# A change to a kernel

A Trainium2 kernel in raw Bass for eight cores. Each change is traced through the code before it is run; then its result is given, and at the end why.

## The inputs

From the reference program:

~~~python
kernel_name = 'mk_seq_preln_d1_jaxref_1024_931f25'
def setup_inputs(seed: int = 0):
    np.random.seed(seed)
    _w = jnp.asarray
    def _L0_attn_setup():
        import jax, jax.numpy as jnp
        import numpy as np
        from jax.scipy.linalg import solve_triangular
        B, T, D = (4, 8192, 1024)
        HEAD_DIM = 128
        CHUNK = 64
        key = jax.random.key(seed)
        ks = jax.random.split(key, 8)
        H = D // HEAD_DIM
        x = jax.random.normal(ks[0], (B, T, D), dtype=jnp.float32)
        W_write = jax.random.normal(ks[1], (D, D), dtype=jnp.float32) * 0.02
        W_gate = jax.random.normal(ks[2], (H, D), dtype=jnp.float32) * 0.02
        W_out = jax.random.normal(ks[3], (D, D), dtype=jnp.float32) * 0.02
        W_beta = jax.random.normal(ks[4], (H, D), dtype=jnp.float32) * 0.02
        W_alpha = jax.random.normal(ks[5], (H, D), dtype=jnp.float32) * 0.02
        u = jax.random.uniform(ks[6], (H,), dtype=jnp.float32)
        dt = jnp.exp(u * (jnp.log(jnp.float32(0.1)) - jnp.log(jnp.float32(0.001))) + jnp.log(jnp.float32(0.001)))
        dt_bias = dt + jnp.log(-jnp.expm1(-dt))
        A_log = jnp.log(jax.random.uniform(ks[7], (H,), dtype=jnp.float32, minval=0.001, maxval=16.0))
        return {'x': x, 'W_write': W_write, 'W_gate': W_gate, 'W_out': W_out, 'W_beta': W_beta, 'W_alpha': W_alpha, 'dt_bias': dt_bias, 'A_log': A_log}
    _L0_attn_in = _L0_attn_setup()
    def _L0_ffn_setup():
        import jax, jax.numpy as jnp
        import numpy as np
        NUM_EXPERTS = 4
        key = jax.random.key(seed)
        ks = jax.random.split(key, 8)
        B, L, H = (8, 2048, 1024)
        F = 4 * H
        s = 0.02
        x = jax.random.normal(ks[0], (B, L, H), dtype=jnp.float32)
        Wr = jax.random.normal(ks[1], (H, NUM_EXPERTS), dtype=jnp.float32) * s
        br = jnp.zeros((NUM_EXPERTS,), dtype=jnp.float32)
        We1 = jax.random.normal(ks[2], (NUM_EXPERTS, H, F), dtype=jnp.float32) * s
        be1 = jnp.zeros((NUM_EXPERTS, F), dtype=jnp.float32)
        We2 = jax.random.normal(ks[3], (NUM_EXPERTS, F, H), dtype=jnp.float32) * s
        be2 = jnp.zeros((NUM_EXPERTS, H), dtype=jnp.float32)
        return {'x': x, 'Wr': Wr, 'br': br, 'We1': We1, 'be1': be1, 'We2': We2, 'be2': be2}
    _L0_ffn_in = _L0_ffn_setup()
    _d = {
        "L0_attn_x": _L0_attn_in["x"],
        "L0_attn_W_write": _L0_attn_in["W_write"],
        "L0_attn_W_gate": _L0_attn_in["W_gate"],
        "L0_attn_W_out": _L0_attn_in["W_out"],
        "L0_attn_W_beta": _L0_attn_in["W_beta"],
        "L0_attn_W_alpha": _L0_attn_in["W_alpha"],
        "L0_attn_dt_bias": _L0_attn_in["dt_bias"],
        "L0_attn_A_log": _L0_attn_in["A_log"],
        "L0_ffn_Wr": _L0_ffn_in["Wr"],
        "L0_ffn_br": _L0_ffn_in["br"],
        "L0_ffn_We1": _L0_ffn_in["We1"],
        "L0_ffn_be1": _L0_ffn_in["be1"],
        "L0_ffn_We2": _L0_ffn_in["We2"],
        "L0_ffn_be2": _L0_ffn_in["be2"],
    }
    _x0 = _d["L0_attn_x"]
    _d["L0_attn_x"] = jax.random.normal(jax.random.fold_in(jax.random.key(seed), 1), (8, 2048, 1024), dtype=_x0.dtype)
    del _x0
    return _d
~~~

## The kernel

This version passes the check below. Parts that the changes do not touch are left out, as marked.

~~~python
from contextlib import ExitStack
import numpy as np
import concourse.bass as bass
import concourse.mybir as mybir
from concourse.bass_utils import run_bass_kernel_spmd
F32 = mybir.dt.float32
BF16 = mybir.dt.bfloat16
I32 = mybir.dt.int32
U16 = mybir.dt.uint16
AF = mybir.ActivationFunctionType
ALU = mybir.AluOpType
AX = mybir.AxisListType
D = 1024
H = 8
KC = 8
NE = 4
FG = 8
NT = 19
NSTG = 8
def host_constants():
    c = {}
    c["c_ident"] = np.eye(128, dtype=np.float32)
# ... lines 23 to 54 left out
def build_nc(T):
    NCH = T // 128
    nc = bass.Bass("TRN2", target_bir_lowering=False)
    dr = {}
    def din(name, shape):
        dr[name] = nc.dram_tensor(name, list(shape), F32, kind="ExternalInput").ap()
# ... lines 61 to 68 left out
    out_d = nc.dram_tensor("out", [T, D], F32, kind="ExternalOutput").ap()
    xr_d = nc.dram_tensor("xr_s", [T + 1, 1040], U16, kind="Internal").ap()
    x2_d = nc.dram_tensor("x2_s", [T, D], F32, kind="Internal").ap()
    x2n_d = nc.dram_tensor("x2n_s", [T, D], BF16, kind="Internal").ap()
    be1_d = nc.dram_tensor("be1_s", [8, 4096], BF16, kind="Internal").ap()
    be2_d = nc.dram_tensor("be2_s", [8, 1024], BF16, kind="Internal").ap()
    with ExitStack() as st:
        def sem(name):
            return st.enter_context(nc.semaphore(name))
        w1 = [st.enter_context(nc.sbuf_tensor("w1_%d" % i, [128, NE * 512], BF16)).ap() for i in range(8)]
        w2 = [st.enter_context(nc.sbuf_tensor("w2_%d" % i, [128, NE * 512], BF16)).ap() for i in range(8)]
        ww, wo = [w[:, 0:1024] for w in w2], [w[:, 1024:2048] for w in w2]
        ABYTES = 147200
        arena = st.enter_context(nc.sbuf_tensor("arena", [128, ABYTES // 4], F32)).ap()
# ... lines 83 to 85 left out
        def take(cols, dt=F32):
            a = pos[0]
            pos[0] = a + (cols * size[dt] + 3) // 4 * 4
            assert pos[0] <= ABYTES, pos[0]
            return views[dt][:, a // size[dt]: a // size[dt] + cols]
        def take3(a, b, dt=F32):
            return take(a * b, dt).rearrange("p (a b) -> p a b", a=a)
        identb = take(128, BF16)
        lg = take3(NCH, 4)
# ... lines 95 to 125 left out
        wg = take3(KC, 24, BF16)
        upto, after, ones = take(128), take(128), take(128)
        mask = take3(2, 128)
        wr = take3(4, 1024)
        br, csum = take(4), take(4)
        bias24, nexpa = take(24), take(8)
        up20 = take(1)
# ... lines 133 to 142 left out
        mv = take3(4, 2)
# ... lines 144 to 147 left out
        nsp = take3(2, 24)
        dcy = take3(2, 8)
# ... lines 150 to 152 left out
        EM = take(H * 256).rearrange("p (h a i) -> p h a i", h=H, a=2)
        kk, qq, qe = take3(H, 128, BF16), take3(H, 128, BF16), take3(H, 128, BF16)
        ken, kdw = take3(2, 1024, BF16), take3(2, 1024, BF16)
        KQ = take(H * 256, BF16).rearrange("p (h a i) -> p h a i", h=H, a=2)
        qeT = take(2 * 1024, BF16).rearrange("p (b h i) -> p b h i", b=2, h=H)
        PA = take(2 * H * 256, BF16).rearrange("p (b h a i) -> p b h a i", b=2, h=H, a=2)
# ... lines 159 to 165 left out
        x2 = take(1024)
        x2n = take(1024, BF16)
        junk = take(1024, BF16)
        sb6 = take3(2, 6)
        q2, l2 = take(1), take(1)
        st2 = take3(2, 1)
        lgr = take(8)
# ... lines 173 to 178 left out
        pk = [st.enter_context(nc.psum_tensor("bank%d" % i, [128, 512], F32)).ap() for i in range(8)]
# ... lines 180 to 185 left out
        def place(ring, *name):
            b = step["all"] % 8
            step["all"] += 1
            unit[name] = (b, turns[b])
            turns[b] += 1
            return unit[name]
        def is_full(*name):
            b, j = unit[name]
            return filled[b], j + 1
        def is_out(*name):
            b, j = unit[name]
            return emptied[b], j + 1
        d_c, d_w, d_bl, d_bs, d_z = sem("d_c"), sem("d_w"), sem("d_bl"), sem("d_bs"), sem("d_z")
        d_x = [sem("d_x0"), sem("d_x1")]
        d_re = [sem("d_re0"), sem("d_re1")]
        d_sh = [sem("d_sh0"), sem("d_sh1")]
        d_xr, d_x2, d_x2n = sem("d_xr"), sem("d_x2"), sem("d_x2n")
        d_w1, d_w2, d_be1, d_be2 = sem("d_w1"), sem("d_w2"), sem("d_be1"), sem("d_be2")
        d_xg = [sem("d_xg%d" % i) for i in range(NSTG)]
        d_yg, d_rc, d_out = sem("d_yg"), sem("d_rc"), sem("d_out")
        v_set, v_be, v_q9, v_z, v_g, v_dec = (sem("v_set"), sem("v_be"), sem("v_q9"), sem("v_z"),
                                              sem("v_g"), sem("v_dec"))
        v_xln, v_sta, v_x2n = sem("v_xln"), sem("v_sta"), sem("v_x2n")
        v_ln2, v_rt = sem("v_ln2"), sem("v_rt")
        v_oh, v_op, v_idx = sem("v_oh"), sem("v_op"), sem("v_idx")
        a_set, a_rn, a_ln, a_gb, a_r2 = sem("a_set"), sem("a_rn"), sem("a_ln"), sem("a_gb"), sem("a_r2")
        a_ee = sem("a_ee")
        g_set, g_sd, g_dt, g_kq, g_sb, g_xres = (sem("g_set"), sem("g_sd"), sem("g_dt"), sem("g_kq"),
                                                 sem("g_sb"), sem("g_xres"))
        g_em, g_qe, g_ken, g_r1, g_kdw, g_sc = (sem("g_em"), sem("g_qe"), sem("g_ken"), sem("g_r1"),
                                                sem("g_kdw"), sem("g_sc"))
        def col(t, n=128):
            return t[:, :, None].broadcast_to([t.shape[0], t.shape[1], n])
        def prog_sync(e):
            e.dma_start(be_f[:, 0:128], dr["be1"]).then_inc(d_bl, 16)
            e.dma_start(be_f[:, 128:160], dr["be2"]).then_inc(d_bl, 16)
            e.dma_start(xb[:, 0], dr["x"][0:128]).then_inc(d_x[0], 16)
            for t, n in ((upto, "c_upto"), (after, "c_after"), (ones, "c_ones"),
                         (mask.rearrange("p a i -> p (a i)"), "c_mask"), (br, "brR"),
                         (bias24, "bias24"), (nexpa, "alg"), (wr.rearrange("p e d -> p (e d)"), "wrR")):
                e.dma_start(t, dr[n]).then_inc(d_c, 16)
            e.dma_start(up20, dr["c_up20"]).then_inc(d_c, 16)
            e.wait_ge(v_be, 1)
            e.dma_start(be1_d[0:4].rearrange("r (a c) -> (r a) c", c=128), be_h[:, 0:128]).then_inc(d_bs, 16)
            e.dma_start(be1_d[4:8].rearrange("r (a c) -> (r a) c", c=128), be_l[:, 0:128]).then_inc(d_bs, 16)
            e.dma_start(be2_d[0:4].rearrange("r (a c) -> (r a) c", c=32), be_h[:, 128:160]).then_inc(d_bs, 16)
            e.dma_start(be2_d[4:8].rearrange("r (a c) -> (r a) c", c=32), be_l[:, 128:160]).then_inc(d_bs, 16)
            e.wait_ge(g_set, 1)
            e.dma_start(xr_d[0:1], Sb.rearrange("p b h i -> p (b h i)")[0:1, 0:1040].bitcast(U16)).then_inc(d_z, 16)
            e.wait_ge(d_z, 16)
            for it in range(-2, NCH + 2):
                a, o, c = it + 2, it - 1, it + 3
                if c < NCH:
                    if c >= 2:
                        e.wait_ge(v_xln, c - 1)
                    e.dma_start(xb[:, c % 2], dr["x"][c * 128:(c + 1) * 128]).then_inc(d_x[c % 2], 16)
                if 0 <= o < NCH:
                    if o >= 2:
                        e.wait_ge(*is_out("OP", o - 2, 1))
                    e.dma_start(xre[:, o % 2], dr["x"][o * 128:(o + 1) * 128]).then_inc(d_re[o % 2], 16)
                if a < NCH:
                    e.wait_ge(v_xln, a + 1)
                    e.dma_start(xr_d[a * 128 + 1:a * 128 + 129], xr[:, a % 2].bitcast(U16)).then_inc(d_xr, 16)
                    e.wait_ge(d_xr, 16 * (a + 1))
                    if a >= 2:
                        e.wait_ge(g_kdw, a - 1)
                    e.dma_start(xsh[:, a % 2].bitcast(U16), xr_d[a * 128:(a + 1) * 128]).then_inc(d_sh[a % 2], 16)
                if 0 <= o < NCH:
                    e.wait_ge(*is_out("OP", o, 0))
                    e.wait_ge(*is_out("OP", o, 1))
                    e.dma_start(x2_d[o * 128:(o + 1) * 128], x2).then_inc(d_x2, 16)
                r = it - 1
                if 0 <= r < NCH:
                    e.wait_ge(v_x2n, r + 1)
                    e.dma_start(x2n_d[r * 128:(r + 1) * 128], x2n).then_inc(d_x2n, 16)
            e.wait_ge(v_rt, NCH)
            e.dma_start(iota, dr["c_iota"]).then_inc(d_rc, 16)
            e.dma_start(cols, dr["c_cols"]).then_inc(d_rc, 16)
            e.wait_ge(v_idx, 1)
            e.wait_ge(d_bs, 64)
            e.dma_start(be2s[0:8], be2_d[:]).then_inc(d_be2, 16)
            for g in range(FG):
# ... lines 268 to 270 left out
        def pe_square(e, n, k, g):
            p, q = (k - 1) % 2, k % 2
            hs = range(4 * g, 4 * g + 4)
            if k == 1:
                e.wait_ge(*is_out("Q0", n))
            else:
                e.wait_ge(*is_out("Q", n, k - 1, g))
                if k == 2:
                    e.wait_ge(g_r1, n + 1)
                else:
                    e.wait_ge(*is_out("R", n, k - 1, g))
            def P(h):
                return PA[:, n % 2, h, 0] if k == 1 else Pk[:, p, h]
            def Q(h):
                return Q0[:, h] if k == 1 else Qk[:, p, h]
            def R(h):
                return R1[:, h] if k == 2 else Rk[:, p, h]
            if k <= 6:
                b, j = place("n", "Q", n, k, g)
                e.wait_ge(emptied[b], j)
                if 2 <= k:
                    e.wait_ge(*is_out("P", n, k - 1, g))
                for i, h in enumerate(hs):
                    m = e.matmul(pk[b][:, i * 128:(i + 1) * 128], P(h), Q(h), start=True, stop=True)
                m.then_inc(filled[b], 1)
            if k <= 5:
                b, j = place("n", "P", n, k, g)
                e.wait_ge(emptied[b], j)
                for i, h in enumerate(hs):
                    m = e.matmul(pk[b][:, i * 128:(i + 1) * 128], Q(h), P(h), start=True, stop=True)
                m.then_inc(filled[b], 1)
            if k >= 2:
                b, j = place("n", "R", n, k, g)
                e.wait_ge(emptied[b], j)
                for i, h in enumerate(hs):
                    m = e.matmul(pk[b][:, i * 128:(i + 1) * 128], Q(h), R(h), start=True, stop=True)
                m.then_inc(filled[b], 1)
        def pe_transposes(e, name, n, src):
            b, j = place("s", name, n)
            e.wait_ge(emptied[b], j)
            for h in range(8):
                m = e.transpose(pkb[b][:, h * 128:(h + 1) * 128], src(h), identb)
            m.then_inc(filled[b], 1)
        def pe_state(e, name, n, g, lhs, rhs, lhs2=None, rhs2=None):
            b, j = place("s", name, n, g)
            e.wait_ge(emptied[b], j)
            for i in range(4):
                h = 4 * g + i
                m = e.matmul(pk[b][:, i * 128:(i + 1) * 128], lhs(h), rhs(h), start=True, stop=lhs2 is None)
                if lhs2 is not None:
                    m = e.matmul(pk[b][:, i * 128:(i + 1) * 128], lhs2(h), rhs2(h), start=False, stop=True)
            m.then_inc(filled[b], 1)
        def pe_wide(e, name, n, half, lhs, w):
            b, j = place("s", name, n, half)
            e.wait_ge(emptied[b], j)
            for k in range(KC):
                m = e.matmul(pk[b][:, :], lhs(k), w[k][:, half * 512:(half + 1) * 512],
                             start=(k == 0), stop=(k == KC - 1))
            m.then_inc(filled[b], 1)
        def pe_gram(e, n, hp):
            b, j = place("s", "GA", n, hp)
            e.wait_ge(emptied[b], j)
            for i in range(2):
                h = 2 * hp + i
                m = e.matmul(pk[b][:, i * 256:(i + 1) * 256], KQ[:, h, 0], KQ[:, h].rearrange("p a i -> p (a i)"),
                             start=True, stop=True)
            m.then_inc(filled[b], 1)
        def prog_tensor(e):
            e.wait_ge(d_c, 16 * 9)
            e.wait_ge(g_set, 1)
            e.wait_ge(d_w, 16 * 18)
            for it in range(-2, NCH + 1):
                n, b_, d, a = it, it + 1, it - 1, it + 2
                okn, okb, okd, oka = 0 <= n < NCH, 0 <= b_ < NCH, 0 <= d < NCH, a < NCH
                dp, bp, ap = d % 2, b_ % 2, a % 2
                if okn:
                    pe_square(e, n, 1, 0)
                if okd:
# ... lines 349 to 352 left out
                    pe_state(e, "WT", d, 1, lambda h: ken[:, dp, h * 128:(h + 1) * 128], lambda h: Rk[:, 1, h])
                if okn:
                    pe_square(e, n, 1, 1)
                if okb:
                    e.wait_ge(v_dec, b_ + 1)
                    b, j = place("s", "DS", b_)
                    e.wait_ge(emptied[b], j)
                    e.matmul(pk[b][:, 0:8], upto, dcy[:, bp], start=True, stop=True)
                    e.matmul(pk[b][:, 8:16], after, dcy[:, bp], start=True, stop=True)
                    e.matmul(pk[b][:, 16:24], ones, dcy[:, bp], start=True, stop=True).then_inc(filled[b], 1)
                if okn:
                    pe_square(e, n, 2, 0)
                if okd:
                    e.wait_ge(*is_out("WT", d, 0))
                    if d:
                        e.wait_ge(g_sb, d)
                    pe_state(e, "U", d, 0, lambda h: Rk[:, 1, h], lambda h: vt[:, d % 3, h * 128:(h + 1) * 128],
                             lambda h: WT[:, h], lambda h: Sb[:, 1 - dp, h])
# ... lines 371 to 395 left out
                if okb:
                    e.wait_ge(g_dt, b_ + 1)
                    b, j = place("s", "E", b_, 0)
                    e.wait_ge(emptied[b], j)
# ... lines 400 to 420 left out
                if okb:
                    e.wait_ge(g_kq, b_ + 1)
                    pe_transposes(e, "K", b_, lambda h: kk[:, h])
                    pe_transposes(e, "QT", b_, lambda h: qq[:, h])
                if okn:
                    pe_square(e, n, 5, 1)
                if okd:
                    e.wait_ge(*is_out("OT", d, 0))
                    e.wait_ge(*is_out("OT", d, 1))
                    pe_wide(e, "OP", d, 0, lambda k: oT[:, k], wo)
                if okn:
                    pe_square(e, n, 6, 0)
                if okb:
                    e.wait_ge(*is_out("K", b_))
                    e.wait_ge(*is_out("QT", b_))
                    pe_gram(e, b_, 0)
                    pe_gram(e, b_, 1)
                if okd:
                    pe_wide(e, "OP", d, 1, lambda k: oT[:, k], wo)
                if okn:
                    pe_square(e, n, 6, 1)
                if okb:
                    pe_gram(e, b_, 2)
                    pe_gram(e, b_, 3)
                if oka:
                    pe_wide(e, "V", a, 0, lambda k: xT[:, k], ww)
                if okn:
                    pe_square(e, n, 7, 0)
                if okb:
                    e.wait_ge(g_qe, b_ + 1)
                    pe_transposes(e, "QE", b_, lambda h: qe[:, h])
# ... lines 452 to 474 left out
        def give_back(e, first, value):
            for a in list(nc.allocations)[first:]:
                e.free_register(type(value.val)(a.name, value.val.engine))
# ... lines 478 to 535 left out
        def act_out(e, dst, src, *name):
            b, j = unit[name]
            e.wait_ge(filled[b], j + 1)
            e.copy(dst, src(b)).then_inc(emptied[b], 1)
        def flat(b):
            return pk[b].rearrange("p (h i) -> p h i", i=128)
        def flatb(b):
            return pkb[b].rearrange("p (h i) -> p h i", i=128)
        def act_square(e, n, k):
            for g in range(2):
                hs = slice(4 * g, 4 * g + 4)
                if k <= 6:
                    act_out(e, Qk[:, k % 2, hs], flat, "Q", n, k, g)
                if k <= 5:
                    act_out(e, Pk[:, k % 2, hs], flat, "P", n, k, g)
        def prog_scalar(e):
            e.wait_ge(d_c, 16 * 9)
            e.activation(nexpa, nexpa, AF.Exp).then_inc(a_set, 1)
            for it in range(-2, NCH + 1):
                n, b_, d, a = it, it + 1, it - 1, it + 2
                okn, okb, okd, oka = 0 <= n < NCH, 0 <= b_ < NCH, 0 <= d < NCH, a < NCH
                r = it - 2
                if oka:
                    e.wait_ge(v_q9, a + 1)
                    e.activation(l9[:, a % 2], q9[:, a % 2], AF.Ln, scale=float(2.0 ** 40))
                    e.drain()
                    e.activation(sta[:, a, 0:1], l9[:, a % 2, 8:9], AF.Exp, scale=-0.5, bias=up20)
                    e.activation(xr[:, a % 2, 1024:1040].bitcast(F32), l9[:, a % 2, 0:8], AF.Exp, scale=-0.5,
                                 bias=up20).then_inc(a_rn, 1)
                if okn:
                    act_square(e, n, 1)
                if okd:
                    for g in range(2):
                        b, j = unit["WT", d, g]
                        e.wait_ge(filled[b], j + 1)
                        e.mul(WT[:, 4 * g:4 * g + 4], flat(b), -1.0).then_inc(emptied[b], 1)
                if okb:
                    b, j = unit["DS", b_]
                    e.wait_ge(filled[b], j + 1)
                    e.activation(ee[:, b_ % 3], pk[b][:, 0:24], AF.Exp).then_inc(emptied[b], 1)
                if okn:
                    act_square(e, n, 2)
                if okd:
                    act_out(e, uu[:, 0:4], flat, "U", d, 0)
                    act_out(e, uu[:, 4:8], flat, "U", d, 1)
                if okn:
                    act_square(e, n, 3)
                if okd:
                    act_out(e, oT[:, 0:4], flat, "OT", d, 0)
# ... lines 585 to 588 left out
                if okb:
                    b, j = unit["E", b_, 0]
                    e.wait_ge(filled[b], j + 1)
                    e.activation(dtE[:, 0:4], flat(b), AF.Exp).then_inc(emptied[b], 1)
                if okd:
                    act_out(e, oT[:, 4:8], flat, "OT", d, 1)
                if okb:
                    b, j = unit["E", b_, 1]
                    e.wait_ge(filled[b], j + 1)
                    e.activation(dtE[:, 4:8], flat(b), AF.Exp).then_inc(emptied[b], 1)
                if oka:
                    e.wait_ge(v_z, a + 1)
                    e.activation(ex[:, a % 2], ex[:, a % 2], AF.Exp, scale=-1.0)
                    e.drain()
                    e.activation(lnu[:, a % 2], ex[:, a % 2], AF.Ln, bias=1.0).then_inc(a_ln, 1)
                if okn:
                    act_square(e, n, 5)
                if oka:
                    e.wait_ge(v_g, a + 1)
                    e.activation(gb[:, a % 2, 0:8], nsp[:, a % 2, 0:8], AF.Exp)
                    e.activation(gb[:, a % 2, 8:16], nsp[:, a % 2, 8:16], AF.Exp, scale=0.5).then_inc(a_gb, 1)
                if okn:
                    act_square(e, n, 6)
                if okb:
                    act_out(e, qeT[:, b_ % 2], flatb, "QE", b_)
                    act_out(e, Q0, flatb, "Q0", b_)
                if okd:
                    e.wait_ge(v_ln2, d + 1)
                    e.activation(l2, q2, AF.Ln)
                    e.drain()
                    e.activation(st2[:, d % 2], l2, AF.Exp, scale=-0.5).then_inc(a_r2, 1)
            e.wait_ge(v_idx, 1)
            for g in range(FG):
                for s in range(NT):
# ... lines 623 to 626 left out
                    e.activation(h1[:, s % 2], pk[b], AF.Relu).then_inc(emptied[b], 1)
        def dve_norm(v, a):
            x = xb[:, a % 2]
            v.wait_ge(d_x[a % 2], 16 * (a // 2 + 1))
            for h in range(H):
                v.bn_stats(s6[:, h], x[:, h * 128:(h + 1) * 128])
            v.drain()
            m = mv[:, a % 2]
            v.bn_aggr(m, s6.rearrange("p h c -> p (h c)"))
            v.drain()
            dmv = dm[:, 0].rearrange("p (h c) -> p h c", c=2)
            dsq = dm[:, 1].rearrange("p (h c) -> p h c", c=2)
            q = q9[:, a % 2]
            v.tensor_scalar(dmv, s6[:, :, 1::3], m[:, 0:1], None, ALU.subtract)
            v.tensor_scalar(q[:, 8:9], m[:, 1:2], 1e-5, None, ALU.add)
            v.drain()
            v.tensor_mul(dsq, dmv, dmv)
            v.reciprocal(r2, q[:, 8:9])
            v.drain()
            v.scalar_tensor_tensor(dmv, dsq, 64.0, s6[:, :, 2::3], ALU.mult, ALU.add)
            v.drain()
            v.tensor_reduce(q[:, 0:8], dmv, AX.X, ALU.add)
            v.drain()
            v.tensor_scalar(q[:, 0:8], q[:, 0:8], r2, 1e-24, ALU.mult, ALU.max).then_inc(v_q9, 1)
        def dve_xln(v, a):
            m, s = mv[:, a % 2], sta[:, a]
            v.wait_ge(a_rn, a + 1)
            v.tensor_scalar(xr[:, a % 2, 0:1024], xb[:, a % 2], m[:, 0:1], s[:, 0:1],
                            ALU.subtract, ALU.mult).then_inc(v_xln, 1)
            v.tensor_scalar(s[:, 1:2], s[:, 0:1], 1.0, None, ALU.add)
            v.scalar_tensor_tensor(s[:, 2:3], m[:, 0:1], -1.0, s[:, 0:1], ALU.mult, ALU.mult).then_inc(v_sta, 1)
        def dve_r(v, n, k):
            for g in range(2):
                hs = slice(4 * g, 4 * g + 4)
                b, j = unit["R", n, k, g]
                v.wait_ge(filled[b], j + 1)
                prev = R1[:, hs] if k == 2 else Rk[:, (k - 1) % 2, hs]
                v.tensor_tensor(Rk[:, k % 2, hs], flat(b), prev, ALU.add).then_inc(emptied[b], 1)
        def dve_out(v, dst, src, *name):
            b, j = unit[name]
            v.wait_ge(filled[b], j + 1)
            v.tensor_copy(dst, src(b)).then_inc(emptied[b], 1)
        def dve_gram(v, n, hp):
            b, j = unit["GA", n, hp]
            v.wait_ge(filled[b], j + 1)
            hs = slice(2 * hp, 2 * hp + 2)
            v.tensor_tensor(PA[:, n % 2, hs].rearrange("p h a i -> p (h a i)"), pk[b],
                            EM[:, hs].rearrange("p h a i -> p (h a i)"), ALU.mult).then_inc(emptied[b], 1)
        def dve_x2(v, d, half):
            b, j = unit["OP", d, half]
            v.wait_ge(filled[b], j + 1)
            hd = slice(half * 512, half * 512 + 512)
            v.tensor_tensor(x2[:, hd], pk[b], xre[:, d % 2, hd], ALU.add).then_inc(emptied[b], 1)
        def dve_v(v, a, half):
            b, j = unit["V", a, half]
            v.wait_ge(filled[b], j + 1)
            v.tensor_tensor(vt[:, a % 3, half * 512:(half + 1) * 512].rearrange("p (h i) -> p h i", i=128), flat(b),
                            col(gb[:, a % 2, 8 + 4 * half:12 + 4 * half]), ALU.mult).then_inc(emptied[b], 1)
        def dve_ln2(v, d):
            v.bn_stats(sb6[:, 0], x2[:, 0:512])
            v.bn_stats(sb6[:, 1], x2[:, 512:1024])
            v.drain()
            v.bn_aggr(mv[:, 2 + d % 2], sb6.rearrange("p h c -> p (h c)"))
            v.drain()
            v.tensor_scalar(q2, mv[:, 2 + d % 2, 1:2], 1e-5, None, ALU.add).then_inc(v_ln2, 1)
        def dve_router(v, r):
            m, q = mv[:, 2 + r % 2], st2[:, r % 2]
            for k in range(4):
                v.scalar_tensor_tensor(junk, x2, 1.0, wr[:, k], ALU.mult, ALU.mult, accum_out=lgr[:, k:k + 1])
                v.drain()
            v.scalar_tensor_tensor(lgr[:, 4:8], csum, m[:, 0:1], lgr[:, 0:4], ALU.mult, ALU.subtract)
            v.wait_ge(a_r2, r + 1)
            if r:
                v.wait_ge(d_x2n, 16 * r)
            v.tensor_scalar(x2n, x2, m[:, 0:1], q, ALU.subtract, ALU.mult).then_inc(v_x2n, 1)
            v.drain()
            v.scalar_tensor_tensor(lg[:, r], lgr[:, 4:8], q, br, ALU.mult, ALU.subtract).then_inc(v_rt, 1)
        def prog_vector(v):
            v.wait_ge(d_bl, 32)
            v.tensor_copy(be_h, be_f)
            v.drain()
            v.tensor_tensor(be_l, be_f, be_h, ALU.subtract).then_inc(v_be, 1)
            v.wait_ge(d_c, 16 * 9)
            v.tensor_reduce(csum, wr, AX.X, ALU.add)
            v.wait_ge(a_set, 1)
            v.tensor_scalar(nexpa, nexpa, -1.0, None, ALU.mult)
            v.wait_ge(g_set, 1)
            for it in range(-2, NCH + 1):
                n, b_, d, a = it, it + 1, it - 1, it + 2
                okn, okb, okd, oka = 0 <= n < NCH, 0 <= b_ < NCH, 0 <= d < NCH, a < NCH
                if oka:
                    dve_norm(v, a)
                if okn:
                    dve_r(v, n, 2)
                if oka:
                    dve_xln(v, a)
                if okn:
                    dve_r(v, n, 3)
                if okd:
                    for g in range(2):
                        b, j = unit["B", d, g]
                        if g == 0:
                            v.wait_ge(g_sd, d + 1)
                        v.wait_ge(filled[b], j + 1)
                        v.tensor_tensor(S[:, 4 * g:4 * g + 4], flat(b), Sd[:, 4 * g:4 * g + 4],
                                        ALU.add).then_inc(emptied[b], 1)
                if okn:
                    dve_r(v, n, 4)
                if oka:
                    b, j = unit["G", a]
                    w = w32[:, a % 2]
                    v.wait_ge(filled[b], j + 1)
                    v.tensor_tensor(w, pk[b][:, 0:24], bias24, ALU.add).then_inc(emptied[b], 1)
                    v.drain()
                    v.scalar_tensor_tensor(ex[:, a % 2], w, -1.0, w, ALU.mult, ALU.max).then_inc(v_z, 1)
                if okn:
                    dve_r(v, n, 5)
# ... lines 744 to 746 left out
                if oka:
                    w = w32[:, a % 2]
                    v.wait_ge(a_ln, a + 1)
                    v.scalar_tensor_tensor(nsp[:, a % 2, 0:16], w[:, 0:16], 0.0, lnu[:, a % 2, 0:16],
                                           ALU.min, ALU.subtract).then_inc(v_g, 1)
                    v.scalar_tensor_tensor(nsp[:, a % 2, 16:24], w[:, 16:24], 0.0, lnu[:, a % 2, 16:24],
                                           ALU.max, ALU.add)
                    v.drain()
                    v.tensor_mul(dcy[:, a % 2], nsp[:, a % 2, 16:24], nexpa).then_inc(v_dec, 1)
                if okd:
                    v.wait_ge(g_xres, d + 1)
                    if d:
                        v.wait_ge(d_x2, 16 * d)
# ... lines 760 to 774 left out
                if okn:
                    dve_r(v, n, 7)
                if oka:
                    dve_v(v, a, 1)
                if okd:
                    v.drain()
                    dve_ln2(v, d)
                    dve_router(v, d)
            dve_route(v)
            for g in range(FG):
                for s in range(NT):
# ... lines 786 to 790 left out
                for s in range(NT):
                    for half in range(2):
                        b, j = unit["y", g, s, half]
                        hd = slice(half * 512, half * 512 + 512)
                        v.wait_ge(filled[b], j + 1)
                        v.tensor_tensor(yacc[:, s, hd], pk[b], yacc[:, s, hd], ALU.add).then_inc(emptied[b], 1)
        def dve_route(v):
            v.wait_ge(d_x2, 16 * NCH)
            v.wait_ge(d_x2n, 16 * NCH)
            v.wait_ge(d_rc, 32)
            v.wait_ge(g_sb, NCH)
            v.drain()
            v.tensor_scalar(beforeb, iota, cols[:, 0:1], None, ALU.is_gt)
# ... lines 804 to 854 left out
            v.tensor_tensor(slot, pk[b][:, 0:64].rearrange("p (n e) -> p n e", e=4), pre[:, cur, 0:NCH],
                            ALU.add).then_inc(emptied[b], 1)
            v.drain()
            v.tensor_tensor(slot, slot, padt[:, None].broadcast_to([128, NCH, 4]), ALU.add)
# ... lines 859 to 891 left out
        def pool_by_head(e, dst, src, s):
            return e.tensor_tensor(dst.rearrange("p (h i) -> p h i", i=128) if len(dst.shape) == 2 else dst,
                                   src.rearrange("p (h i) -> p h i", i=128), col(s), ALU.mult)
        def pool_w1(e, g):
            for k in range(KC):
                e.dma_start(w1[k].rearrange("p (e f) -> p e f", e=NE),
                            dr["we1"].rearrange("e r f -> r e f")
                            [k * 128:(k + 1) * 128, :, g * 512:(g + 1) * 512]).then_inc(d_w1, 16)
        def pool_w2(e, g):
            for i in range(8):
                r, c = (4 * g + i // 2) * 128, i % 2 * 512
                e.dma_start(w2[i].rearrange("p (e d) -> p e d", e=NE),
                            dr["we2"].rearrange("e r d -> r e d")[r:r + 128, :, c:c + 512]).then_inc(d_w2, 16)
        def prog_gpsimd(e):
            e.dma_start(identb, dr["c_ident"]).then_inc(d_w, 16)
            e.dma_start(wg, dr["wgbaT"].rearrange("(k p) c -> p k c", p=128)).then_inc(d_w, 16)
            for k in range(KC):
                e.dma_start(ww[k], dr["wwT"][k * 128:(k + 1) * 128]).then_inc(d_w, 16)
            for k in range(KC):
                e.dma_start(wo[k], dr["woT"][k * 128:(k + 1) * 128]).then_inc(d_w, 16)
            e.memset(S, 0.0)
            e.memset(Sb.rearrange("p b h i -> p (b h i)"), 0.0).then_inc(g_set, 1)
            pool_w1(e, 0)
            e.wait_ge(d_c, 16 * 9)
            e.wait_ge(d_w, 16 * 18)
            for it in range(-2, NCH + 1):
                n, b_, d, a = it, it + 1, it - 1, it + 2
                okn, okb, okd = 0 <= n < NCH, 0 <= b_ < NCH, 0 <= d < NCH
                bp = b_ % 2
                if okd:
                    e.wait_ge(g_sb, d) if d else None
                    e.tensor_tensor(Sd, S, col(ee[:, d % 3, 16:24]), ALU.mult).then_inc(g_sd, 1)
                if okb:
                    e.wait_ge(v_dec, b_ + 1)
                    if b_:
                        e.wait_ge(g_em, b_)
                    e.tensor_tensor(dtE, upto[:, None].broadcast_to([128, H, 128]), col(dcy[:, bp]),
                                    ALU.mult).then_inc(g_dt, 1)
                    e.wait_ge(*is_out("DS", b_))
                    e.wait_ge(d_sh[bp], 16 * (b_ // 2 + 1))
                    s = scl[:, bp]
                    x, xs = xr[:, bp], xsh[:, bp]
                    rn, rs = x[:, 1024:1040].bitcast(F32), xs[:, 1024:1040].bitcast(F32)
                    e.tensor_mul(s[:, 0:8], gb[:, bp, 8:16], rs)
                    e.tensor_mul(s[:, 8:16], gb[:, bp, 0:8], rn).then_inc(g_sc, 1)
                    e.wait_ge(g_sc, 2 * b_ + 1)
                    e.tensor_mul(s[:, 16:24], s[:, 8:16], ee[:, b_ % 3, 0:8])
                    e.tensor_mul(s[:, 24:32], s[:, 0:8], ee[:, b_ % 3, 0:8])
                    e.tensor_mul(s[:, 32:40], s[:, 0:8], ee[:, b_ % 3, 8:16]).then_inc(g_sc, 1)
                    pool_by_head(e, kk, xs[:, 0:1024], s[:, 0:8])
                    pool_by_head(e, qq, x[:, 0:1024], s[:, 8:16]).then_inc(g_kq, 1)
                    e.wait_ge(g_sc, 2 * b_ + 2)
                if okd:
                    e.wait_ge(*is_out("B", d, 0))
                    e.wait_ge(*is_out("B", d, 1))
                    e.tensor_copy(Sb[:, d % 2], S).then_inc(g_sb, 1)
                    e.wait_ge(d_re[d % 2], 16 * (d // 2 + 1))
                    e.wait_ge(v_sta, d + 1)
                    e.tensor_scalar(xre[:, d % 2], xre[:, d % 2], sta[:, d, 1:2], sta[:, d, 2:3],
                                    ALU.mult, ALU.add).then_inc(g_xres, 1)
                if okb:
                    e.wait_ge(*is_out("E", b_, 0))
                    e.wait_ge(*is_out("E", b_, 1))
                    e.tensor_tensor(EM, dtE[:, :, None].broadcast_to([128, H, 2, 128]),
                                    mask[:, None].broadcast_to([128, H, 2, 128]), ALU.mult).then_inc(g_em, 1)
                    pool_by_head(e, qe, x[:, 0:1024], s[:, 16:24]).then_inc(g_qe, 1)
                    pool_by_head(e, ken[:, bp], xs[:, 0:1024], s[:, 24:32]).then_inc(g_ken, 1)
                    for hp in range(4):
                        e.wait_ge(*is_out("GA", b_, hp))
                    e.tensor_tensor(R1, PA[:, bp, :, 0], identb[:, None].broadcast_to([128, H, 128]),
                                    ALU.add).then_inc(g_r1, 1)
                    pool_by_head(e, kdw[:, bp], xs[:, 0:1024], s[:, 32:40]).then_inc(g_kdw, 1)
            last = e.to_reg(T - 1)
            e.wait_ge(v_idx, 1)
# ... lines 966 to 1011 left out
def kernel(**inputs):
    T = 2048
    nc = build_nc(T)
    in_maps = make_in_maps(inputs, T, 8)
    res = run_bass_kernel_spmd(nc, in_maps, core_ids=list(range(8)))
    out = np.stack([np.asarray(r["out"]) for r in res.results], axis=0)
    return np.ascontiguousarray(out, dtype=np.float32)
~~~

## The check

Each version is built for the chip and then run in the instruction-level simulator with its race detector on. The run must end, and the outputs must be finite and agree with the reference within bounds. A version can fail by a data race, a semaphore race, a deadlock, NaN or inf, wrong values, a read of memory that it has not written, or a refusal by the build. The simulator fills memory that was never written with NaN and refuses most reads of bytes that still belong to an earlier tile.

## Change 1, to the kernel above

~~~diff
--- before.py
+++ after.py
@@ -195,7 +195,8 @@
         def is_out(*name):
             b, j = unit[name]
             return emptied[b], j + 1
-        d_c, d_w, d_bl, d_bs, d_z = sem("d_c"), sem("d_w"), sem("d_bl"), sem("d_bs"), sem("d_z")
+        d_c, d_bl, d_bs, d_z = sem("d_c"), sem("d_bl"), sem("d_bs"), sem("d_z")
+        d_id, d_ww, d_wo, d_wr = sem("d_id"), sem("d_ww"), sem("d_wo"), sem("d_wr")
         d_x = [sem("d_x0"), sem("d_x1")]
         d_re = [sem("d_re0"), sem("d_re1")]
         d_sh = [sem("d_sh0"), sem("d_sh1")]
@@ -210,7 +211,7 @@
         v_oh, v_op, v_idx = sem("v_oh"), sem("v_op"), sem("v_idx")
         a_set, a_rn, a_ln, a_gb, a_r2 = sem("a_set"), sem("a_rn"), sem("a_ln"), sem("a_gb"), sem("a_r2")
         a_ee = sem("a_ee")
-        g_set, g_sd, g_dt, g_kq, g_sb, g_xres = (sem("g_set"), sem("g_sd"), sem("g_dt"), sem("g_kq"),
+        g_set, g_dec, g_sd, g_dt, g_kq, g_sb, g_xres = (sem("g_set"), sem("g_dec"), sem("g_sd"), sem("g_dt"), sem("g_kq"),
                                                  sem("g_sb"), sem("g_xres"))
         g_em, g_qe, g_ken, g_r1, g_kdw, g_sc = (sem("g_em"), sem("g_qe"), sem("g_ken"), sem("g_r1"),
                                                 sem("g_kdw"), sem("g_sc"))
@@ -222,9 +223,9 @@
             e.dma_start(xb[:, 0], dr["x"][0:128]).then_inc(d_x[0], 16)
             for t, n in ((upto, "c_upto"), (after, "c_after"), (ones, "c_ones"),
                          (mask.rearrange("p a i -> p (a i)"), "c_mask"), (br, "brR"),
-                         (bias24, "bias24"), (nexpa, "alg"), (wr.rearrange("p e d -> p (e d)"), "wrR")):
+                         (bias24, "bias24"), (nexpa, "alg"), (up20, "c_up20")):
                 e.dma_start(t, dr[n]).then_inc(d_c, 16)
-            e.dma_start(up20, dr["c_up20"]).then_inc(d_c, 16)
+            e.dma_start(wr.rearrange("p e d -> p (e d)"), dr["wrR"]).then_inc(d_wr, 16)
             e.wait_ge(v_be, 1)
             e.dma_start(be1_d[0:4].rearrange("r (a c) -> (r a) c", c=128), be_h[:, 0:128]).then_inc(d_bs, 16)
             e.dma_start(be1_d[4:8].rearrange("r (a c) -> (r a) c", c=128), be_l[:, 0:128]).then_inc(d_bs, 16)
@@ -250,14 +251,14 @@
                     if a >= 2:
                         e.wait_ge(g_kdw, a - 1)
                     e.dma_start(xsh[:, a % 2].bitcast(U16), xr_d[a * 128:(a + 1) * 128]).then_inc(d_sh[a % 2], 16)
+                r = it - 2
+                if 0 <= r < NCH:
+                    e.wait_ge(v_x2n, r + 1)
+                    e.dma_start(x2n_d[r * 128:(r + 1) * 128], x2n).then_inc(d_x2n, 16)
                 if 0 <= o < NCH:
                     e.wait_ge(*is_out("OP", o, 0))
                     e.wait_ge(*is_out("OP", o, 1))
                     e.dma_start(x2_d[o * 128:(o + 1) * 128], x2).then_inc(d_x2, 16)
-                r = it - 1
-                if 0 <= r < NCH:
-                    e.wait_ge(v_x2n, r + 1)
-                    e.dma_start(x2n_d[r * 128:(r + 1) * 128], x2n).then_inc(d_x2n, 16)
             e.wait_ge(v_rt, NCH)
             e.dma_start(iota, dr["c_iota"]).then_inc(d_rc, 16)
             e.dma_start(cols, dr["c_cols"]).then_inc(d_rc, 16)
@@ -275,10 +276,6 @@
                 e.wait_ge(*is_out("Q0", n))
             else:
                 e.wait_ge(*is_out("Q", n, k - 1, g))
-                if k == 2:
-                    e.wait_ge(g_r1, n + 1)
-                else:
-                    e.wait_ge(*is_out("R", n, k - 1, g))
             def P(h):
                 return PA[:, n % 2, h, 0] if k == 1 else Pk[:, p, h]
             def Q(h):
@@ -300,6 +297,10 @@
                     m = e.matmul(pk[b][:, i * 128:(i + 1) * 128], Q(h), P(h), start=True, stop=True)
                 m.then_inc(filled[b], 1)
             if k >= 2:
+                if k == 2:
+                    e.wait_ge(g_r1, n + 1)
+                else:
+                    e.wait_ge(*is_out("R", n, k - 1, g))
                 b, j = place("n", "R", n, k, g)
                 e.wait_ge(emptied[b], j)
                 for i, h in enumerate(hs):
@@ -336,9 +337,8 @@
                              start=True, stop=True)
             m.then_inc(filled[b], 1)
         def prog_tensor(e):
-            e.wait_ge(d_c, 16 * 9)
             e.wait_ge(g_set, 1)
-            e.wait_ge(d_w, 16 * 18)
+            e.wait_ge(d_id, 32)
             for it in range(-2, NCH + 1):
                 n, b_, d, a = it, it + 1, it - 1, it + 2
                 okn, okb, okd, oka = 0 <= n < NCH, 0 <= b_ < NCH, 0 <= d < NCH, a < NCH
@@ -354,7 +354,9 @@
                 if okn:
                     pe_square(e, n, 1, 1)
                 if okb:
-                    e.wait_ge(v_dec, b_ + 1)
+                    if b_ == 0:
+                        e.wait_ge(d_c, 16 * 8)
+                    e.wait_ge(g_dec, b_ + 1)
                     b, j = place("s", "DS", b_)
                     e.wait_ge(emptied[b], j)
                     e.matmul(pk[b][:, 0:8], upto, dcy[:, bp], start=True, stop=True)
@@ -427,6 +429,8 @@
                 if okd:
                     e.wait_ge(*is_out("OT", d, 0))
                     e.wait_ge(*is_out("OT", d, 1))
+                    if d == 0:
+                        e.wait_ge(d_wo, 128)
                     pe_wide(e, "OP", d, 0, lambda k: oT[:, k], wo)
                 if okn:
                     pe_square(e, n, 6, 0)
@@ -443,6 +447,8 @@
                     pe_gram(e, b_, 2)
                     pe_gram(e, b_, 3)
                 if oka:
+                    if a == 0:
+                        e.wait_ge(d_ww, 128)
                     pe_wide(e, "V", a, 0, lambda k: xT[:, k], ww)
                 if okn:
                     pe_square(e, n, 7, 0)
@@ -549,12 +555,15 @@
                 if k <= 5:
                     act_out(e, Pk[:, k % 2, hs], flat, "P", n, k, g)
         def prog_scalar(e):
-            e.wait_ge(d_c, 16 * 9)
+            e.wait_ge(d_c, 16 * 8)
             e.activation(nexpa, nexpa, AF.Exp).then_inc(a_set, 1)
-            for it in range(-2, NCH + 1):
+            for it in range(-2, NCH + 2):
                 n, b_, d, a = it, it + 1, it - 1, it + 2
                 okn, okb, okd, oka = 0 <= n < NCH, 0 <= b_ < NCH, 0 <= d < NCH, a < NCH
                 r = it - 2
+                okr = 0 <= r < NCH
+                if okn:
+                    act_square(e, n, 1)
                 if oka:
                     e.wait_ge(v_q9, a + 1)
                     e.activation(l9[:, a % 2], q9[:, a % 2], AF.Ln, scale=float(2.0 ** 40))
@@ -562,8 +571,6 @@
                     e.activation(sta[:, a, 0:1], l9[:, a % 2, 8:9], AF.Exp, scale=-0.5, bias=up20)
                     e.activation(xr[:, a % 2, 1024:1040].bitcast(F32), l9[:, a % 2, 0:8], AF.Exp, scale=-0.5,
                                  bias=up20).then_inc(a_rn, 1)
-                if okn:
-                    act_square(e, n, 1)
                 if okd:
                     for g in range(2):
                         b, j = unit["WT", d, g]
@@ -573,6 +580,11 @@
                     b, j = unit["DS", b_]
                     e.wait_ge(filled[b], j + 1)
                     e.activation(ee[:, b_ % 3], pk[b][:, 0:24], AF.Exp).then_inc(emptied[b], 1)
+                if okr:
+                    e.wait_ge(v_ln2, r + 1)
+                    e.activation(l2, q2, AF.Ln)
+                    e.drain()
+                    e.activation(st2[:, r % 2], l2, AF.Exp, scale=-0.5).then_inc(a_r2, 1)
                 if okn:
                     act_square(e, n, 2)
                 if okd:
@@ -612,11 +624,6 @@
                 if okb:
                     act_out(e, qeT[:, b_ % 2], flatb, "QE", b_)
                     act_out(e, Q0, flatb, "Q0", b_)
-                if okd:
-                    e.wait_ge(v_ln2, d + 1)
-                    e.activation(l2, q2, AF.Ln)
-                    e.drain()
-                    e.activation(st2[:, d % 2], l2, AF.Exp, scale=-0.5).then_inc(a_r2, 1)
             e.wait_ge(v_idx, 1)
             for g in range(FG):
                 for s in range(NT):
@@ -654,7 +661,7 @@
             v.tensor_scalar(xr[:, a % 2, 0:1024], xb[:, a % 2], m[:, 0:1], s[:, 0:1],
                             ALU.subtract, ALU.mult).then_inc(v_xln, 1)
             v.tensor_scalar(s[:, 1:2], s[:, 0:1], 1.0, None, ALU.add)
-            v.scalar_tensor_tensor(s[:, 2:3], m[:, 0:1], -1.0, s[:, 0:1], ALU.mult, ALU.mult).then_inc(v_sta, 1)
+            v.tensor_scalar(s[:, 2:3], m[:, 0:1], s[:, 0:1], -1.0, ALU.mult, ALU.mult).then_inc(v_sta, 1)
         def dve_r(v, n, k):
             for g in range(2):
                 hs = slice(4 * g, 4 * g + 4)
@@ -689,37 +696,53 @@
             v.bn_aggr(mv[:, 2 + d % 2], sb6.rearrange("p h c -> p (h c)"))
             v.drain()
             v.tensor_scalar(q2, mv[:, 2 + d % 2, 1:2], 1e-5, None, ALU.add).then_inc(v_ln2, 1)
-        def dve_router(v, r):
+        def dve_dot(v, r, k):
+            v.scalar_tensor_tensor(junk, x2, 1.0, wr[:, k], ALU.mult, ALU.mult, accum_out=lgr[:, k:k + 1])
+            v.drain()
+        def dve_x2n(v, r):
             m, q = mv[:, 2 + r % 2], st2[:, r % 2]
-            for k in range(4):
-                v.scalar_tensor_tensor(junk, x2, 1.0, wr[:, k], ALU.mult, ALU.mult, accum_out=lgr[:, k:k + 1])
-                v.drain()
-            v.scalar_tensor_tensor(lgr[:, 4:8], csum, m[:, 0:1], lgr[:, 0:4], ALU.mult, ALU.subtract)
             v.wait_ge(a_r2, r + 1)
             if r:
                 v.wait_ge(d_x2n, 16 * r)
             v.tensor_scalar(x2n, x2, m[:, 0:1], q, ALU.subtract, ALU.mult).then_inc(v_x2n, 1)
-            v.drain()
-            v.scalar_tensor_tensor(lg[:, r], lgr[:, 4:8], q, br, ALU.mult, ALU.subtract).then_inc(v_rt, 1)
+        def dve_logits(v, r):
+            m, q = mv[:, 2 + r % 2], st2[:, r % 2]
+            v.scalar_tensor_tensor(lgr[:, 5:8], csum[:, 1:4], m[:, 0:1], lgr[:, 1:4], ALU.mult, ALU.subtract)
+            v.drain()
+            v.scalar_tensor_tensor(lg[:, r, 1:4], lgr[:, 5:8], q, br[:, 1:4], ALU.mult, ALU.subtract).then_inc(v_rt, 1)
+        def dve_router_set(v):
+            v.wait_ge(d_wr, 16)
+            v.tensor_tensor(wr[:, 1:4], wr[:, 1:4], wr[:, 0:1].broadcast_to([128, 3, 1024]), ALU.subtract)
+            v.tensor_tensor(br[:, 1:4], br[:, 1:4], br[:, 0:1].broadcast_to([128, 3]), ALU.subtract)
+            v.memset(lg, 0.0)
+            v.drain()
+            v.tensor_reduce(csum[:, 1:4], wr[:, 1:4], AX.X, ALU.add)
+            v.drain()
         def prog_vector(v):
             v.wait_ge(d_bl, 32)
             v.tensor_copy(be_h, be_f)
             v.drain()
             v.tensor_tensor(be_l, be_f, be_h, ALU.subtract).then_inc(v_be, 1)
-            v.wait_ge(d_c, 16 * 9)
-            v.tensor_reduce(csum, wr, AX.X, ALU.add)
+            dve_norm(v, 0)
+            v.wait_ge(d_c, 16 * 8)
             v.wait_ge(a_set, 1)
             v.tensor_scalar(nexpa, nexpa, -1.0, None, ALU.mult)
             v.wait_ge(g_set, 1)
-            for it in range(-2, NCH + 1):
+            for it in range(-2, NCH + 2):
                 n, b_, d, a = it, it + 1, it - 1, it + 2
                 okn, okb, okd, oka = 0 <= n < NCH, 0 <= b_ < NCH, 0 <= d < NCH, a < NCH
-                if oka:
-                    dve_norm(v, a)
+                r = it - 2
+                okr = 0 <= r < NCH
+                if it == 0:
+                    dve_router_set(v)
+                if okr:
+                    dve_dot(v, r, 1)
                 if okn:
                     dve_r(v, n, 2)
                 if oka:
                     dve_xln(v, a)
+                if okr:
+                    dve_dot(v, r, 2)
                 if okn:
                     dve_r(v, n, 3)
                 if okd:
@@ -730,8 +753,13 @@
                         v.wait_ge(filled[b], j + 1)
                         v.tensor_tensor(S[:, 4 * g:4 * g + 4], flat(b), Sd[:, 4 * g:4 * g + 4],
                                         ALU.add).then_inc(emptied[b], 1)
+                if okr:
+                    dve_dot(v, r, 3)
                 if okn:
                     dve_r(v, n, 4)
+                if okr:
+                    dve_x2n(v, r)
+                    dve_logits(v, r)
                 if oka:
                     b, j = unit["G", a]
                     w = w32[:, a % 2]
@@ -750,9 +778,7 @@
                     v.scalar_tensor_tensor(nsp[:, a % 2, 0:16], w[:, 0:16], 0.0, lnu[:, a % 2, 0:16],
                                            ALU.min, ALU.subtract).then_inc(v_g, 1)
                     v.scalar_tensor_tensor(nsp[:, a % 2, 16:24], w[:, 16:24], 0.0, lnu[:, a % 2, 16:24],
-                                           ALU.max, ALU.add)
-                    v.drain()
-                    v.tensor_mul(dcy[:, a % 2], nsp[:, a % 2, 16:24], nexpa).then_inc(v_dec, 1)
+                                           ALU.max, ALU.add).then_inc(v_dec, 1)
                 if okd:
                     v.wait_ge(g_xres, d + 1)
                     if d:
@@ -779,7 +805,8 @@
                 if okd:
                     v.drain()
                     dve_ln2(v, d)
-                    dve_router(v, d)
+                if a + 1 < NCH:
+                    dve_norm(v, a + 1)
             dve_route(v)
             for g in range(FG):
                 for s in range(NT):
@@ -903,26 +930,30 @@
                 e.dma_start(w2[i].rearrange("p (e d) -> p e d", e=NE),
                             dr["we2"].rearrange("e r d -> r e d")[r:r + 128, :, c:c + 512]).then_inc(d_w2, 16)
         def prog_gpsimd(e):
-            e.dma_start(identb, dr["c_ident"]).then_inc(d_w, 16)
-            e.dma_start(wg, dr["wgbaT"].rearrange("(k p) c -> p k c", p=128)).then_inc(d_w, 16)
+            e.dma_start(identb, dr["c_ident"]).then_inc(d_id, 16)
+            e.dma_start(wg, dr["wgbaT"].rearrange("(k p) c -> p k c", p=128)).then_inc(d_id, 16)
             for k in range(KC):
-                e.dma_start(ww[k], dr["wwT"][k * 128:(k + 1) * 128]).then_inc(d_w, 16)
+                e.dma_start(ww[k], dr["wwT"][k * 128:(k + 1) * 128]).then_inc(d_ww, 16)
             for k in range(KC):
-                e.dma_start(wo[k], dr["woT"][k * 128:(k + 1) * 128]).then_inc(d_w, 16)
+                e.dma_start(wo[k], dr["woT"][k * 128:(k + 1) * 128]).then_inc(d_wo, 16)
             e.memset(S, 0.0)
             e.memset(Sb.rearrange("p b h i -> p (b h i)"), 0.0).then_inc(g_set, 1)
-            pool_w1(e, 0)
-            e.wait_ge(d_c, 16 * 9)
-            e.wait_ge(d_w, 16 * 18)
+            e.wait_ge(d_c, 16 * 8)
+            e.wait_ge(d_id, 32)
             for it in range(-2, NCH + 1):
                 n, b_, d, a = it, it + 1, it - 1, it + 2
                 okn, okb, okd = 0 <= n < NCH, 0 <= b_ < NCH, 0 <= d < NCH
                 bp = b_ % 2
+                if it == 1:
+                    pool_w1(e, 0)
+                if okb:
+                    e.wait_ge(v_dec, b_ + 1)
+                    e.tensor_mul(dcy[:, bp], nsp[:, bp, 16:24], nexpa).then_inc(g_dec, 1)
                 if okd:
                     e.wait_ge(g_sb, d) if d else None
                     e.tensor_tensor(Sd, S, col(ee[:, d % 3, 16:24]), ALU.mult).then_inc(g_sd, 1)
                 if okb:
-                    e.wait_ge(v_dec, b_ + 1)
+                    e.wait_ge(g_dec, b_ + 1)
                     if b_:
                         e.wait_ge(g_em, b_)
                     e.tensor_tensor(dtE, upto[:, None].broadcast_to([128, H, 128]), col(dcy[:, bp]),
~~~

### Trace

1. Hunks in order.
- Semaphores: `d_w` becomes `d_id`, `d_ww`, `d_wo`; `d_wr` and `g_dec` are new.
- prog_sync: `up20` joins the eight `d_c` loads, `wr` goes to `d_wr`; the x2n store uses `r = it - 2` and precedes the x2 store.
- pe_square: the `g_r1`/`R` waits move down to the R matmuls.
- prog_tensor: start waits only `g_set` and `d_id` 32; `d_c` 128 and `g_dec` at DS, `d_wo` at OP, `d_ww` at V.
- prog_scalar: one more trip; `act_square(1)` precedes the norm; the Ln/Exp for `st2` moves after DS for `r`.
- DVE: `s[:, 2:3]` by tensor_scalar; router split into dot, x2n, logits, set; norm one chunk ahead; `v_dec` sits on the nsp write.
- Pool: new semaphores, `pool_w1(e, 0)` at `it == 1`, the `dcy` product on Pool.

2. Do the counts match? `d_c` has `upto, after, ones, mask, br, bias24, nexpa, up20`: 8 loads, 128, as all printed waits now say. `d_id` gets two loads, 32. `d_ww` and `d_wo` get `KC` = 8 each, 128. `d_wr` gets one, 16. Four semaphores net are added; the Trainium skill's overview gives 256 per core. Counts agree.

3. Who waits before the first read of each constant on PE? `identb` and `wg` are under `d_id`. `upto`, `after`, `ones` are first used at DS with `b_ == 0` (it = -1), behind `e.wait_ge(d_c, 16 * 8)`; E comes later in the same trip. `ww` is read first by V at a = 0, half 0, behind `d_ww`; `wo` by OP at d = 0, half 0, behind `d_wo`. The second halves follow on PE. Lines 400 to 420 are partly left out, so any use there is not claimed.

4. pe_square with the later wait, k = 2: Q matmuls read `Pk`, `Qk` only, and `is_out("Q")` and `is_out("P")` remain before them. Only `R(h)` reads `R1`/`Rk`, now directly behind its wait. At k = 7 neither Q nor P is built, and R still waits Q6 and R6. Could ACT overwrite `Qk[k % 2]` early? It waits on `filled` of step k, issued after the R matmuls of k-1 for that group; the PSUM page says matmuls complete in program order. `place` order is unchanged, so no bank changes its turn.

5. Norm one chunk ahead. Before the loop `dve_norm(v, 0)` needs only `d_x[0]` 16, whose DMA precedes the sync wait on `v_be`. At it = -2 the tail runs norm(1), with chunk 1 loaded under c = 1. Middle, it = 5: norm(8) waits `d_x[0]` 16*5; sync issued c = 8 at it = 5 after `v_xln` 7, meaning xln(6) is done with `xb[0]`. Last: a + 1 = 16 at it = 13 is skipped. `mv[0]` and `q9[0]` of chunk 6: xln(6) on DVE read `mv` and waited `a_rn` 7, after ACT read `q9`. No overwrite.

6. With `v_q9` early, can ACT write `xr[:, a % 2, 1024:1040]` while chunk a-2 is still read? At it = 5, a = 7, the old chunk is 5 = n. `act_square(e, n, 1)` now comes first; its bank is filled only after `is_out("Q0", 5)`. That follows the K transposes and gram of 5, behind `g_kq` 6, which Pool raises after its `rn` read gated by `g_sc`. The DMA read of that row finished before `d_sh`, which Pool awaited. The order of ACT statements closes this; at it = -2 and -1 the slots are fresh.

7. Moved `dcy`. Pool waits `v_dec` b_+1, reads `nsp[:, bp, 16:24]`, increments `g_dec`, and waits `g_dec` b_+1 before `col(dcy[:, bp])`, so the same-engine read is covered. `nexpa` was negated by DVE long before `v_dec`, with drains between. Does DVE overwrite `nsp` of b_ = 5 while Pool reads it? The write for a = 7 is in DVE trip 5, after `dve_r(v, 5, 2)`, whose fill waits `g_r1` 6, later on Pool. Overwriting `dcy[bp]` two chunks on follows Pool's own `is_out("DS", b_)` and E waits. All operands are SBUF, legal on Pool.

8. Could the new PE wait on Pool lock? For DS at trip it, Pool must end trip it-1, which needs GA of b_ = it, emptied by DVE in trip it-1. Nothing there needs DS of the next trip. No cycle.

9. Delayed router, d = 3 at it = 4, r = 3 at it = 5. ln2(3) writes `q2` and `mv[3]`; ACT at trip 5 waits `v_ln2` 4 and raises `a_r2` 4; `dve_x2n` waits it before the next ln2 can rewrite `q2`. All dots and `x2n` precede `dve_x2(4)` on DVE, which also waits `d_x2` 64 for the x2 store. Sync trip 5 waits `v_x2n` 4, then OP 4: same order as DVE, and the old order would have locked there. Last trip, it = 17, r = 15: ACT, DVE and sync all reach it; every other printed guard is false.

10. Losing the end-of-trip `a_r2` wait: does DVE run ahead of ACT? `a_rn` in xln still bounds ACT to the same trip while chunks remain, and `a_r2` bounds it afterwards. Double buffers hold.

11. Router values. `wr[:, 1:4]` and `br[:, 1:4]` become differences, drained before `csum[:, 1:4]`; this runs at it = 0, the first dot at it = 2. `lg[:, :, 0]` is 0 from the memset, and `lgr[:, 0]`, `lgr[:, 4]` and `csum[:, 0]` have no printed reader. Stored values are negated logits shifted by expert 0, which a choice or softmax over experts ignores. dve_route is partly left out. Shapes [128, 3, 1024] and [128, 3] match. `s[:, 2:3]` is m times s times -1, as before; `s[:, 0:1]` is awaited from ACT.

12. `pool_w1(e, 0)` at it = 1 fills w1, apart from the arena and from `ww`/`wo`; still one round of eight. The x2n store and `iota` load keep `v_rt` and `d_rc` order.

13. No fault follows from the steps. The riskiest new access is ACT's write of `xr[..., 1024:1040]`, closed by `act_square(e, n, 1)` standing before it; next is the shifted `lg`, whose consumer is partly left out. The forecast is a pass.

Verdict before the run: it passes the check (chance of passing: 86 in 100).

### Result

The version passed the check. It also gave the right result on a Trainium2 chip.

## Why change 1 passed

A near version failed with a data race:

~~~text
RaceCondition: Single-core race (core 0)
WRITE(arena) without proper synchronization with prior op WRITE(arena) which is DVE instruction #174, but this WRITE is only synchronized with DVE instructions through #173.
Prior Instruction I-18298 : DVE TensorScalarPtr out=[dt.bfloat16@arena_set+69852:[[73600, 128], [1, 1024]], dt.float32@arena_set+35455:[[36800, 128], [1, 1]]] in=[dt.float32@arena_set+33390:[[36800, 128], [1, 1024]], 1, dt.float32@arena_set+2016:[[36800, 128], [1, 1024]]] op0=AluOpType.mult reverse0=False op1=AluOpType.mult reverse1=False apply_transpose=False is_tensor_scalar_addr=False is_scalar_tensor_tensor=True is_tensor_tensor_scan=False negate_second_output=False 
[cut]
~~~

From that version to this one:

~~~diff
--- before.py
+++ after.py
@@ -699,4 +699,5 @@
         def dve_dot(v, r, k):
             v.scalar_tensor_tensor(junk, x2, 1.0, wr[:, k], ALU.mult, ALU.mult, accum_out=lgr[:, k:k + 1])
+            v.drain()
         def dve_x2n(v, r):
             m, q = mv[:, 2 + r % 2], st2[:, r % 2]
~~~

Splitting the router is the easiest place to break. `dve_dot` is issued three times per chunk, and each call writes the whole of `junk` and one column of `lgr` through `accum_out`. DVE work such as `dve_r` now stands between the calls, but none of the printed lines between them drains. The line that keeps it right is the `v.drain()` at the end of `dve_dot`.

The near version differs only by that missing drain. Its message names as the prior write a `TensorScalarPtr` with a bf16 output of 1024 columns and a one-column fp32 output, which fits the dot's `junk` and `lgr[:, k:k + 1]`. The later WRITE is only ordered after DVE instructions through #173, one short of #174. The message is cut before naming that write; in the printed code only another dot writes `junk`, and the next one is the dot for `k` = 2, after `dve_r` and `dve_xln`.

The rule comes from the message: the checker does not count issue order on DVE as ordering two writes of the same bytes. The Vector engine page states a related rule only for reads after writes. What the missing drain would do on a chip is not shown here. The older `dve_router` had the same drain after each dot.

The moved waits hold as well: `e.wait_ge(g_dec, b_ + 1)` on PE and Pool covers the new `dcy` writer.

The trace in hindsight. No step looked at the `v.drain()` inside `dve_dot`, the line whose removal raced; the pass was reached through the moved waits and buffers, chiefly steps 5 to 9.

Step 9 is false in "the old order would have locked there". With the x2 store ahead of the x2n store for `r = it - 2`, DVE at trip 5 needs only `d_x2n` 48 and `d_x2` 64, both from stores issued by trip 4, so no cycle forms.

Step 6 rested on left-out lines for the work between the gram of chunk 5 and `Q0`. Step 11 left `dve_route` open; the result settles that the shifted `lg` is accepted there.

To carry over. When a run of same-engine operations that share a scratch output such as `junk` is split up among other work, check that each one still carries its drain or a semaphore before the next write of that scratch.
